# A change to a kernel

A Trainium2 kernel in Tile for eight cores. Each change is traced through the code before it is run; then its result is given, and at the end why.

## The inputs

From the reference program:

~~~python
kernel_name = 'mk_cond_resid_d4_seqx_r2_f6d737'
~~~

The reference program's inputs, by name, type and shape, before any split over the cores:

~~~text
x: bfloat16 [8, 512, 512]
cond_1024: bfloat16 [8, 512]
L0_cond_W_z: bfloat16 [512, 512]
L0_cond_U_z: bfloat16 [512, 512]
L0_cond_C_z: bfloat16 [512, 512]
L0_cond_b_z: bfloat16 [512]
L0_cond_W_r: bfloat16 [512, 512]
L0_cond_U_r: bfloat16 [512, 512]
L0_cond_C_r: bfloat16 [512, 512]
L0_cond_b_r: bfloat16 [512]
L0_cond_W: bfloat16 [512, 512]
L0_cond_U: bfloat16 [512, 512]
L0_cond_C: bfloat16 [512, 512]
L0_cond_b: bfloat16 [512]
L1_cond_conv_b: bfloat16 [512]
L1_cond_Wp: bfloat16 [512, 128]
L1_cond_bp: bfloat16 [128]
L1_cond_Ws: bfloat16 [512, 64]
L1_cond_bs: bfloat16 [64]
L1_cond_A_log: bfloat16 [64]
L1_cond_dt_log: bfloat16 [64]
L1_cond_Wo: bfloat16 [64, 512]
L1_cond_bo: bfloat16 [512]
L2_cond_W: bfloat16 [512, 1024]
L2_cond_b: bfloat16 [512]
L2_cond_alpha: bfloat16 [512]
L3_cond_base_up: bfloat16 [512, 512]
L3_cond_base_down: bfloat16 [512, 512]
L3_cond_ln_gamma: bfloat16 [512]
L3_cond_ln_beta: bfloat16 [512]
L3_cond_W1: bfloat16 [512, 512]
L3_cond_bias1: bfloat16 [512]
L3_cond_W2: bfloat16 [512, 16384]
L3_cond_bias2: bfloat16 [16384]
~~~

## The kernel

This version passes the check below.

~~~python
import math
from concourse import mybir
import concourse.bass as bass
from concourse.masks import make_identity
from concourse.kernels.custom_comms.mesh import tile_mesh_alltoall_device
AF = mybir.ActivationFunctionType
OP = mybir.AluOpType
BF = mybir.dt.bfloat16
F32 = mybir.dt.float32
AX = mybir.AxisListType
CORES = ("core_a", "core_b", "hbm")
GROUPS = [list(range(8))]
D, T, W, NW, P = 512, 512, 128, 4, 130
K0, K2, NJ = 3, 3, 3
TOL = 2.0 ** -7
def input_shard_spec():
    return {
        "x": (CORES, None, None),
        "L0_cond_C_r": (None, CORES),
        "L0_cond_C_z": (None, CORES),
        "L0_cond_C": (None, CORES),
        "L3_cond_W2": (None, CORES),
        "L3_cond_bias2": (CORES,),
    }
def kernel(tc, ins, outs):
    nc = tc.nc
    out = outs[0]
    V, S, G, PE, SP = nc.vector, nc.scalar, nc.gpsimd, nc.tensor, nc.sync
    I = {k: (v[:] if not isinstance(v, bass.AP) else v) for k, v in ins.items()}
    from contextlib import ExitStack
    with ExitStack() as st:
        cp = st.enter_context(tc.sbuf_pool(name="const", bufs=1))
        ep = st.enter_context(tc.sbuf_pool(name="big", bufs=1))
        hp_ = st.enter_context(tc.sbuf_pool(name="hst", bufs=2))
        wk = st.enter_context(tc.sbuf_pool(name="work", bufs=1))
        pg = st.enter_context(tc.psum_pool(name="pg", bufs=6))
        pm = st.enter_context(tc.psum_pool(name="pm", bufs=2))
        made = {}
        def ct(shape, dt, name):
            if name not in made:
                made[name] = cp.tile(shape, dt, name=name)
            return made[name]
        def psm():
            return pm.tile([128, 512], F32, name="m")
        def psg():
            return pg.tile([128, 512], F32, name="g")
        def mm(o, l, r, start=False, stop=False):
            PE.matmul(o, l, r, start=start, stop=stop, skip_group_check=True)
        def fl(t):
            return t[:].rearrange("p c t -> p (c t)")
        def row(v):
            return v.rearrange("(o e) -> o e", o=1)
        def split(v):
            return v.rearrange("(c p) e -> p c e", p=128)
        big = {}
        def half(slot, i, name):
            if slot not in big:
                big[slot] = ep.tile([128, 8, 512], BF, name=slot)
            v = big[slot][:, 4 * i:4 * i + 4, :]
            SP.dma_start(out=v, in_=split(I[name]))
            return v
        rows = ct([8, 512], BF, "rows")
        xn = ct([128, 4, 512], BF, "xn")
        Cs = ct([128, 3, 4, 2, 64], BF, "Cs")
        SP.dma_start(out=rows[:], in_=I["cond_1024"])
        SP.dma_start(out=xn[:], in_=split(I["x"][0]))
        for g, nm in enumerate(("L0_cond_C_r", "L0_cond_C_z", "L0_cond_C")):
            SP.dma_start(out=Cs[:, g, :, 0, :], in_=split(I[nm]))
        Wr = half("e0", 0, "L0_cond_W_r")
        Wz = half("e0", 1, "L0_cond_W_z")
        Wh = half("e1", 0, "L0_cond_W")
        Ur = half("e2", 0, "L0_cond_U_r")
        Uz = half("e2", 1, "L0_cond_U_z")
        Uh = half("e1", 1, "L0_cond_U")
        ident = ct([128, 128], BF, "ident")
        make_identity(nc, ident[:])
        vrow = ct([128, 3, 512], BF, "vrow")
        V.memset(vrow[:], 0.0)
        for g, nm in enumerate(("L0_cond_b_r", "L0_cond_b_z", "L0_cond_b")):
            G.dma_start(out=vrow[64:65, g, :], in_=row(I[nm]))
        rows2 = ct([6, 512], BF, "rows2")
        G.memset(rows2[:], 0.0)
        ones = ct([128, 128], BF, "ones")
        V.memset(ones[:], 1.0)
        brow = ct([128, 2, 512], BF, "brow")
        V.memset(brow[:], 0.0)
        Wsp = ct([128, 4, 128], BF, "Wsp")
        V.memset(Wsp[:], 0.0)
        Wop = ct([128, 512], BF, "Wop")
        V.memset(Wop[:], 0.0)
        xT = []
        def xtr(w):
            ps = psg()
            for dcs in range(4):
                mm(ps[:, dcs * 128:(dcs + 1) * 128], xn[:, w, dcs * 128:(dcs + 1) * 128], ident[:], start=dcs == 0, stop=dcs == 3)
            t = ct([128, 4, W], BF, f"xT{w}")
            S.copy(fl(t), ps[:])
            xT.append(t)
        vs = ct([128, 8, 4], BF, "vs")
        V.memset(vs[:], 0.0)
        vg = ct([128, 8, 4], BF, "vg")
        condT = ct([128, 4, 8], BF, "condT")
        cps = psm()
        for kc in range(4):
            mm(cps[:, kc * 8:kc * 8 + 8], rows[:, kc * 128:(kc + 1) * 128], ident[0:8, 0:8], start=kc == 0, stop=kc == 3)
        V.tensor_copy(fl(condT), cps[:, 0:32])
        for g in range(3):
            V.tensor_copy(Cs[:, g, :, 1, :], Cs[:, g, :, 0, :])
        vps = psm()
        for g in range(3):
            for kc in range(4):
                mm(vps[:, g * 8:g * 8 + 8], Cs[:, g, kc, :, :].rearrange("p a e -> p (a e)"), condT[:, kc, :],
                   start=(g == 0 and kc == 0), stop=kc == 3)
        vpv = vps[:, 0:24].rearrange("p (g b) -> p b g", g=3)
        V.tensor_copy(vs[:, :, 0:3], vpv)
        V.tensor_tensor(vs[64:128, :, 0:3], vpv[64:128], vs[64:128, :, 0:3], OP.subtract)
        tile_mesh_alltoall_device(tc, vg[:], vs[:], "R P S F -> S P R F", replica_groups=GROUPS)
        xtr(0)
        xtr(1)
        id2 = ct([128, 64], BF, "id2")
        V.tensor_tensor(id2[:], ident[:, 0:64], ident[:, 64:128], OP.add)
        for g in range(3):
            ps = psm()
            for r in range(8):
                mm(ps[0:1, r * 64:(r + 1) * 64], vg[:, r, g:g + 1], id2[:], start=r == 0, stop=r == 7)
            V.tensor_copy(vrow[0:1, g, :], ps[0:1, :])
            V.tensor_tensor(vrow[32:33, g, :], ps[0:1, :], vrow[0:1, g, :], OP.subtract)
        A0, B0 = [], []
        for w in range(NW):
            for lst, nm in ((A0, "A0"), (B0, "B0")):
                t = ct([128, 4, P], BF, f"{nm}_{w}")
                G.memset(t[:, :, 0:2], 0.0)
                lst.append(t)
        stats = ct([128, 4, NW], F32, "stats")
        def amax(i, w, src):
            V.tensor_reduce(stats[:, i, w:w + 1], src if i % 2 else src[:, 0:1, :], AX.XY, OP.max, apply_absolute_value=True)
        def xproj(ps, Wt, g, w):
            for m in range(4):
                sl = slice(m * 128, (m + 1) * 128)
                for kc in range(4):
                    mm(ps[:, sl], Wt[:, kc, sl], xT[w][:, kc, :], start=(m == 0 and kc == 0))
            for m in range(4):
                sl = slice(m * 128, (m + 1) * 128)
                mm(ps[:, sl], vrow[:, g, sl], ones[:], stop=True)
        def prop(ps, Ut, rhs):
            for m in range(4):
                sl = slice(m * 128, (m + 1) * 128)
                for kc in range(4):
                    mm(ps[:, sl], Ut[:, kc, sl], rhs(kc), stop=kc == 3)
        hst = {}
        s2 = lambda t: t[:, :, 2:P]
        s1 = lambda t: t[:, :, 1:P - 1]
        def wt_(nm, w, shape=(128, 4, W), dt=BF):
            return wk.tile(list(shape), dt, name=f"{nm}{w if nm in ('lh', 'u2') else w % 2}")
        def L0(w):
            pr, pz = psg(), psg()
            xproj(pr, Wr, 0, w)
            xproj(pz, Wz, 1, w)
            px = psm()
            xproj(px, Wh, 2, w)
            z = wt_("z", w)
            hh = wt_("hh", w)
            xh = wt_("xh", w, (128, 512))
            S.activation(fl(z), pz[:], AF.Sigmoid)
            S.activation(fl(hh), px[:], AF.Tanh)
            S.activation(s2(A0[w]), pz[:].rearrange("p (c t) -> p c t", c=4), AF.Sigmoid, scale=-1.0)
            S.copy(xh[:], px[:])
            hv = hp_.tile([128, 4, P], BF, name=f"h{w}")
            if w:
                G.tensor_copy(B0[w][:, :, 1:2], hst[w - 1][:, :, P - 1:P])
            V.tensor_tensor(s2(B0[w]), z[:], hh[:], OP.mult)
            V.tensor_tensor_scan(fl(hv), fl(A0[w]), fl(B0[w]), 0.0, OP.mult, OP.add)
            hst[w] = hv
            yield
            dl = hv
            for k in range(K0):
                hold = hst[w]
                prop(pr, Ur, lambda kc: dl[:, kc, 1:P - 1])
                r = wt_("r", w)
                S.activation(fl(r), pr[:], AF.Sigmoid)
                prop(pz, Uz, lambda kc: dl[:, kc, 1:P - 1])
                rh = wt_("rh", w)
                V.tensor_tensor(rh[:], r[:], s1(hold), OP.mult)
                z = wt_("z", w)
                S.activation(fl(z), pz[:], AF.Sigmoid)
                S.activation(s2(A0[w]), pz[:].rearrange("p (c t) -> p c t", c=4), AF.Sigmoid, scale=-1.0)
                ps = psm()
                mm(ps[:], ident[:], xh[:], start=True)
                prop(ps, Uh, lambda kc: rh[:, kc, :])
                hh = wt_("hh", w)
                S.activation(fl(hh), ps[:], AF.Tanh)
                if w:
                    G.tensor_copy(B0[w][:, :, 1:2], hst[w - 1][:, :, P - 1:P])
                V.tensor_tensor(s2(B0[w]), z[:], hh[:], OP.mult)
                hv = hp_.tile([128, 4, P], BF, name=f"h{w}")
                V.tensor_tensor_scan(fl(hv), fl(A0[w]), fl(B0[w]), 0.0, OP.mult, OP.add)
                hst[w] = hv
                if k < K0 - 1:
                    dl = wk.tile([128, 4, P], BF, name=f"d{w % 2}")
                    V.tensor_tensor(dl[:, :, 1:P], hv[:, :, 1:P], hold[:, :, 1:P], OP.subtract)
                    if k == K0 - 2:
                        amax(0, w, s2(dl))
                else:
                    dq = wt_("dq", w)
                    G.tensor_tensor(dq[:], s2(hv), s2(hold), OP.subtract)
                    amax(1, w, dq[:])
                yield
        Wp = ct([128, 4, 128], BF, "Wp")
        SP.dma_start(out=Wp[:], in_=split(I["L1_cond_Wp"]))
        SP.dma_start(out=Wsp[:, :, 0:64], in_=split(I["L1_cond_Ws"]))
        Wo_n = ct([64, 512], BF, "Wo_n")
        SP.dma_start(out=Wo_n[:], in_=I["L1_cond_Wo"])
        for nm, r, c0, n in (("L2_cond_alpha", 0, 0, 512), ("L3_cond_ln_gamma", 1, 0, 512),
                             ("L3_cond_ln_beta", 2, 0, 512), ("L1_cond_conv_b", 3, 0, 512),
                             ("L1_cond_bp", 4, 0, 128), ("L1_cond_A_log", 4, 128, 64),
                             ("L1_cond_dt_log", 4, 256, 64), ("L1_cond_bs", 4, 384, 64)):
            SP.dma_start(out=rows2[r:r + 1, c0:c0 + n], in_=row(I[nm]))
        SP.dma_start(out=Wop[64:65, :], in_=row(I["L1_cond_bo"]))
        SP.dma_start(out=brow[0:1, 0, :], in_=row(I["L2_cond_b"]))
        SP.dma_start(out=brow[0:1, 1, :], in_=row(I["L3_cond_bias1"]))
        rows3 = ct([8, 512], BF, "rows3")
        SP.dma_start(out=rows3[:], in_=I["cond_1024"])
        pid = SP.partition_id()
        ownrow = ct([1, 512], BF, "ownrow")
        SP.dma_start(out=ownrow[:], in_=I["cond_1024"][bass.ds(pid, 1), :])
        W2dh = []
        f0 = ep.tile([128, 8, 512], BF, name="f0")[:].rearrange("p a b -> p (a b)").rearrange("p (c e) -> p c e", c=4)
        for i in range(2):
            SP.dma_start(out=f0[:, 2 * i:2 * i + 2, :], in_=split(I["L2_cond_W"][i * 256:(i + 1) * 256, :]))
        f1 = ep.tile([128, 8, 512], BF, name="f1")
        W1 = f1[:, 0:4, :]
        SP.dma_start(out=W1, in_=split(I["L3_cond_W1"]))
        b2row = ct([1, 2048], BF, "b2row")
        SP.dma_start(out=b2row[:], in_=row(I["L3_cond_bias2"]))
        w2src = split(I["L3_cond_W2"])
        W2s = []
        for c in range(4):
            if c % 2 == 0:
                f2 = ep.tile([128, 8 * 516], BF, name=f"f{2 + c // 2}")
            W2s.append(f2[:, 2048 * (c % 2):2048 * (c % 2) + 2048])
            SP.dma_start(out=W2s[c], in_=w2src[:, c, :])
        Bdn = f1[:, 4:8, :]
        SP.dma_start(out=Bdn, in_=split(I["L3_cond_base_down"]))
        Bup = ct([128, 4, 512], BF, "Bup")
        SP.dma_start(out=Bup[:], in_=split(I["L3_cond_base_up"]))
        sm = ct([64, 4], F32, "sm")
        cols = ct([128, 4, 6], F32, "cols")
        crow = ct([128, 4, 1], BF, "crow")
        convb = ct([128, 4], BF, "convb")
        dec = ct([64, 1], F32, "dec")
        decB = ct([64, 2 * W], F32, "decB")
        Wpk = ct([128, 8, 4, 128], BF, "Wpk")
        biasP = ct([128, 1], F32, "biasP")
        tiny = ct([64, 4], F32, "tiny")
        yb = [ct([128, 2 * W], BF, f"yb{i}") for i in range(2)]
        def prepL1():
            cps = psm()
            for kc in range(4):
                mm(cps[:, kc * 8:kc * 8 + 6], rows2[:, kc * 128:(kc + 1) * 128], ident[0:6, 0:6], start=kc == 0, stop=True)
                mm(cps[:, kc * 8 + 6:kc * 8 + 7], ownrow[:, kc * 128:(kc + 1) * 128], ident[0:1, 0:1], stop=True)
            cv = cps[:, 0:32].rearrange("p (c n) -> p c n", c=4)
            V.tensor_copy(cols[:], cv[:, :, 0:6])
            V.tensor_copy(crow[:], cv[:, :, 6:7])
            V.tensor_copy(convb[:], cols[:, :, 3])
            S.activation(sm[:, 0:2], cols[0:64, 1:3, 4], AF.Softplus)
            S.activation(tiny[0:1, 0:1], sm[0:1, 0:1], AF.Sigmoid)
            V.tensor_copy(sm[:, 2:3], cols[0:64, 3, 4:5])
            V.tensor_tensor(dec[:], sm[:, 0:1], sm[:, 1:2], OP.mult)
            V.tensor_scalar(dec[:], dec[:], -1.0, 1.0, OP.mult, OP.add)
            V.tensor_scalar(decB[:, 0:W], ones[0:64, :], dec[:, 0:1], None, OP.mult)
            V.tensor_copy(decB[:, W:2 * W], decB[:, 0:W])
            V.tensor_scalar(Wop[0:64, :], Wo_n[:], sm[:, 1:2], None, OP.mult)
            yield
            for kc in range(4):
                V.tensor_tensor(Wpk[:, :, kc, :], Wp[:, kc:kc + 1, :].broadcast_to([128, 8, 128]),
                                condT[:, kc, :].rearrange("p (k o) -> p k o", o=1).broadcast_to([128, 8, 128]), OP.mult)
                yield
            bps = psm()
            for kc in range(4):
                mm(bps[:, 0:1], Wp[:, kc, :], convb[:, kc:kc + 1], start=kc == 0, stop=kc == 3)
            V.tensor_tensor(biasP[:], bps[:, 0:1], cols[:, 0, 4:5], OP.add)
            for t in yb:
                G.memset(t[:], 0.0)
                G.memset(t[64:65, :], 1.0)
            yield
        x1p, Ss, x2s = {}, {}, {}
        def L1(p):
            N = 2 * W
            x1 = ct([128, 4, 8 + N], BF, f"x1_{p}")
            if p:
                G.tensor_copy(x1[:, :, 0:8], x1p[p - 1][:, :, N:N + 8])
            else:
                G.memset(x1[:, :, 0:8], 0.0)
            for i in range(2):
                V.tensor_tensor(x1[:, :, 8 + i * W:8 + (i + 1) * W], xT[2 * p + i][:], s2(hst[2 * p + i]), OP.add)
            x1p[p] = x1
            ps = psm()
            for k in range(8):
                for kc in range(4):
                    mm(ps[:, 0:N], Wpk[:, k, kc, :], x1[:, kc, 1 + k:1 + k + N], start=(k == 0 and kc == 0), stop=(k == 7 and kc == 3))
            for kc in range(4):
                mm(ps[:, N:2 * N], Wsp[:, kc, :], x1[:, kc, 8:8 + N], stop=kc == 3)
            Bt = wk.tile([64, N], F32, name="Bt")
            S.activation(Bt[:], ps[0:64, 0:N], AF.Softplus, bias=biasP[0:64, 0:1])
            S.activation(tiny[0:1, 0:1], Bt[0:1, 0:1], AF.Sigmoid)
            Ct = wk.tile([64, N], F32, name="Ct")
            S.activation(Ct[:], ps[64:128, 0:N], AF.Tanh, bias=biasP[64:128, 0:1])
            bu = wk.tile([64, N], F32, name="bu")
            V.scalar_tensor_tensor(bu[:], ps[0:64, N:2 * N], sm[:, 2:3], Bt[:], OP.add, OP.mult)
            sc = ct([64, N], F32, f"sc{p}")
            V.tensor_tensor_scan(sc[:], decB[:], bu[:], Ss[p - 1][:, N - 1:N] if p else 0.0, OP.mult, OP.add)
            Ss[p] = sc
            y = yb[p % 2]
            V.tensor_tensor(y[0:64, :], Ct[:], sc[:], OP.mult)
            yield
            for i in range(2):
                po = psm()
                for m in range(4):
                    sl = slice(m * 128, (m + 1) * 128)
                    mm(po[:, sl], ident[:], x1[:, m, 8 + i * W:8 + (i + 1) * W], start=m == 0)
                    mm(po[:, sl], Wop[:, sl], y[:, i * W:(i + 1) * W], stop=True)
                x2 = ct([128, 4, W], BF, f"x2_{2 * p + i}")
                S.copy(fl(x2), po[:])
                x2s[2 * p + i] = x2
            yield
        WzT = ct([128, 4, 512], BF, "WzT")
        WhT = ct([128, 4, 512], BF, "WhT")
        lkc = ct([128, 4], F32, "lkc")
        leakB = ct([128, 4, W], BF, "leakB")
        def prepL2():
            for dst, off in ((WhT, 0), (WzT, 512)):
                for ec in range(4):
                    ps = psm()
                    for dc in range(4):
                        mm(ps[:, dc * 128:(dc + 1) * 128], f0[:, dc, off + ec * 128:off + (ec + 1) * 128], ident[:], start=dc == 0, stop=True)
                    S.copy(dst[:, ec, :], ps[:])
                    yield
            V.tensor_scalar(lkc[:], cols[:, :, 0], -1.0, 1.0, OP.mult, OP.add)
            for c in range(4):
                V.tensor_scalar(leakB[:, c, :], ones[:], lkc[:, c:c + 1], None, OP.mult)
            yield
        h2 = {}
        def gate_x(pt, x2):
            for m in range(4):
                sl = slice(m * 128, (m + 1) * 128)
                for kc in range(4):
                    mm(pt[:, sl], WzT[:, kc, sl], x2[:, kc, :], start=(m == 0 and kc == 0))
                mm(pt[:, sl], brow[:, 0, sl], ones[:], stop=True)
        def L2(w, E):
            x2 = x2s[w]
            pt = psg()
            gate_x(pt, x2)
            g = wt_("g2", w)
            S.activation(fl(g), pt[:], AF.Sigmoid)
            u = wt_("u2", w)
            V.tensor_tensor(u[:], g[:], x2[:], OP.mult)
            hb = ct([128, 4, P], BF, f"hb{w}")
            def setinit():
                G.tensor_copy(hb[:, :, 1:2], h2[w - 1][:, :, P - 1:P] if w else crow[:])
            setinit()
            S.activation(s2(hb), u[:], AF.Tanh)
            h2[w] = hb
            for j in range(NJ):
                lh = wt_("lh", w)
                E.tensor_tensor(lh[:], leakB[:], s1(hb), OP.mult)
                s = wt_("s_", w)
                V.tensor_tensor(s[:], lh[:], u[:], OP.add)
                S.activation(s2(hb), s[:], AF.Tanh)
                yield
            if w % 2:
                setinit()
            lh = wt_("lh", w)
            G.tensor_tensor(lh[:], leakB[:], s1(hb), OP.mult)
            yield
            dl = hb
            for k in range(K2):
                prop(pt, WhT, lambda kc: dl[:, kc, 1:P - 1])
                g = wt_("g2", w)
                S.activation(fl(g), pt[:], AF.Sigmoid)
                u = wt_("u2", w)
                V.tensor_tensor(u[:], g[:], x2[:], OP.mult)
                s = wt_("s_", w)
                V.tensor_tensor(s[:], lh[:], u[:], OP.add)
                y = wt_("y_", w)
                S.activation(fl(y), fl(s), AF.Tanh)
                q = wt_("q_", w)
                S.activation(fl(q), fl(y), AF.Square)
                V.tensor_tensor(s2(B0[w]), y[:], s2(hb), OP.subtract)
                q1 = wt_("q1_", w)
                V.tensor_scalar(q1[:], q[:], -1.0, 1.0, OP.mult, OP.add)
                V.tensor_tensor(s2(A0[w]), q1[:], leakB[:], OP.mult)
                if w:
                    G.tensor_tensor(B0[w][:, :, 1:2], h2[w - 1][:, :, P - 1:P], hb[:, :, 1:2], OP.subtract)
                else:
                    G.memset(B0[w][:, :, 1:2], 0.0)
                dl = wk.tile([128, 4, P], BF, name=f"dd{w % 2}")
                V.tensor_tensor_scan(fl(dl), fl(A0[w]), fl(B0[w]), 0.0, OP.mult, OP.add)
                if k >= K2 - 2:
                    amax(2 + k - (K2 - 2), w, s2(B0[w]))
                last = k == K2 - 1
                (V if last else G).tensor_tensor(hb[:, :, 1:P], hb[:, :, 1:P], dl[:, :, 1:P], OP.add)
                if not last:
                    lh = wt_("lh", w)
                    G.tensor_tensor(lh[:], leakB[:], s1(hb), OP.mult)
                yield
        cf = ct([8, 512], F32, "cf")
        st8 = ct([8, 8], F32, "st8")
        sq8 = ct([8, 512], F32, "sq8")
        cn = ct([8, 512], BF, "cn")
        cT = ct([128, 4, 8], BF, "cT")
        er = ct([128, 32], F32, "er")
        hT = ct([128, 4, 8], BF, "hT")
        hf = ct([128, 32], F32, "hf")
        wsb = xn[0:8].rearrange("p c e -> p (c e)").rearrange("p (r d) -> p r d", r=8)
        wt = ct([128, 4, 512], BF, "wt")
        De = ct([128, 4, 512], BF, "De")
        Ue = ct([128, 4, 512], BF, "Ue")
        def hyper():
            V.tensor_copy(cf[:], rows3[:])
            V.tensor_reduce(st8[:, 0:1], cf[:], AX.X, OP.add)
            V.tensor_scalar(st8[:, 1:2], st8[:, 0:1], 1.0 / 512, None, OP.mult)
            V.tensor_scalar(cf[:], cf[:], st8[:, 1:2], None, OP.subtract)
            V.tensor_tensor(sq8[:], cf[:], cf[:], OP.mult)
            V.tensor_reduce(st8[:, 2:3], sq8[:], AX.X, OP.add)
            V.tensor_scalar(st8[:, 3:4], st8[:, 2:3], 1.0 / 512, 1e-5, OP.mult, OP.add)
            G.memset(st8[:, 5:6], -0.5)
            G.tensor_tensor(st8[:, 4:5], st8[:, 3:4], st8[:, 5:6], OP.pow)
            V.tensor_scalar(cn[:], cf[:], st8[:, 4:5], None, OP.mult)
            ps = psm()
            for kc in range(4):
                mm(ps[:, kc * 8:kc * 8 + 8], cn[:, kc * 128:(kc + 1) * 128], ident[0:8, 0:8], start=kc == 0, stop=True)
            for kc in range(4):
                V.tensor_scalar(cT[:, kc, :], ps[:, kc * 8:kc * 8 + 8], cols[:, kc, 1:2], cols[:, kc, 2:3], OP.mult, OP.add)
            yield
            ps = psm()
            for m in range(4):
                sl = slice(m * 128, (m + 1) * 128)
                for kc in range(4):
                    mm(ps[:, m * 8:m * 8 + 8], W1[:, kc, sl], cT[:, kc, :], start=(m == 0 and kc == 0))
                mm(ps[:, m * 8:m * 8 + 8], brow[:, 1, sl], ones[:, 0:8], stop=True)
            S.activation(er[:], ps[:, 0:32], AF.Erf, scale=1 / math.sqrt(2))
            V.scalar_tensor_tensor(hf[:], er[:], 1.0, ps[:, 0:32], OP.add, OP.mult)
            V.tensor_scalar(fl(hT), hf[:], 0.5, None, OP.mult)
            yield
            for q in range(4):
                ps = psm()
                for kc in range(4):
                    rhs = W2s[kc].rearrange("p (d r) -> p r d", r=8)[:, 2 * q:2 * q + 2, :]
                    mm(ps[0:8, :].rearrange("p (r d) -> p r d", r=2), hT[:, kc, :], rhs, start=kc == 0)
                rhs = b2row[:].rearrange("p (d r) -> p r d", r=8)[:, 2 * q:2 * q + 2, :]
                mm(ps[0:8, :].rearrange("p (r d) -> p r d", r=2), ones[0:1, 0:8], rhs, stop=True)
                S.copy(wsb[:, 2 * q:2 * q + 2, :], ps[0:8, :].rearrange("p (r d) -> p r d", r=2))
                yield
            wd_in = nc.dram_tensor("wd_in", [8, 8, 256], BF)
            wd_out = nc.dram_tensor("wd_out", [8, 8, 256], BF)
            SP.dma_start(out=wd_in[:], in_=wsb)
            tile_mesh_alltoall_device(tc, wd_out[:].rearrange("s r d -> (s r d)"), wd_in[:].rearrange("s r d -> (s r d)"),
                                      "R (S c) -> S (R c)", replica_groups=GROUPS)
            G.memset(wt[:], 0.0)
            for q in range(4):
                SP.dma_start(out=wt[0:8, q, :].rearrange("r (s d) -> r s d", s=2),
                             in_=wd_out[2 * q:2 * q + 2, :, :].rearrange("s r d -> r s d"))
            yield
            for m in range(4):
                sl = slice(m * 128, (m + 1) * 128)
                ps = psm()
                mm(ps[:], ident[:], Bdn[:, m, :], start=True)
                mm(ps[:], wt[:, 2, sl], wt[:, 3, :], stop=True)
                S.copy(De[:, m, :], ps[:])
                ps = psm()
                mm(ps[:], wt[:, 1, sl], wt[:, 0, :], start=True)
                for kc in range(4):
                    mm(ps[:, kc * 128:(kc + 1) * 128], Bup[:, kc, sl], ident[:], stop=True)
                S.mul(Ue[:, m, :], ps[:], 0.5)
                yield
        evs = {}
        def ev_tiles(ws):
            for w in ws:
                if w < 2:
                    evs[w] = ep.tile([128, 8, 512], BF, name=f"f{w}")[:]
                else:
                    n = 516 if w == NW - 1 else 512
                    evs[w] = ep.tile([128, 8 * 516], BF, name=f"f{w}")[:, 0:8 * n].rearrange("p (r f) -> p r f", r=8)
            return [evs[w] for w in ws]
        def L3(w, E, cc, sem):
            x3 = wt_("x3", w)
            E.tensor_tensor(x3[:], x2s[w][:], s2(h2[w]), OP.add)
            ps = psg()
            for m in range(4):
                sl = slice(m * 128, (m + 1) * 128)
                for kc in range(4):
                    mm(ps[:, sl], De[:, kc, sl], x3[:, kc, :], start=(m == 0 and kc == 0), stop=kc == 3)
            e = wt_("e3", w, (128, 512))
            S.activation(e[:], ps[:], AF.Erf, scale=1 / math.sqrt(2))
            mid = wt_("mid", w)
            V.scalar_tensor_tensor(fl(mid), e[:], 1.0, ps[:], OP.add, OP.mult)
            po = psg()
            for l in range(4):
                mm(po[:], mid[:, l, :], Ue[:, l, :], start=l == 0)
            for m in range(4):
                mm(po[:, m * 128:(m + 1) * 128], x3[:, m, :], ident[:], stop=True)
            n = 516 if w == NW - 1 else 512
            ob = wt_(f"ob{n}", w, (128, n))
            S.copy(ob[:, 0:512], po[:])
            if w == NW - 1:
                V.tensor_reduce(ob[:, 512:516], stats[:], AX.X, OP.max)
            inc = cc.remote_dma_broadcast_einops(evs[w], ob[:], remote_sem=sem, repeat="R p f -> S p R f")
            cc.wait_inc(sem, inc, acquire=[evs[w]])
            SP.dma_start(out=out[:, w * W:(w + 1) * W, :].rearrange("r t f -> t r f"), in_=evs[w][:, :, 0:512])
        def gather(ws, E):
            with tc.collective(replica_groups=GROUPS, shared_outs=ev_tiles(ws), sems=len(ws)) as cc:
                for i, w in enumerate(ws):
                    L3(w, E, cc, cc.sems[i])
        def run(*gens):
            gens = list(gens)
            while gens:
                for g in list(gens):
                    try:
                        next(g)
                    except StopIteration:
                        gens.remove(g)
        def chain(*fs):
            for f in fs:
                yield from f()
        def both(*fs):
            gens = [f() for f in fs]
            while gens:
                for g in list(gens):
                    try:
                        next(g)
                    except StopIteration:
                        gens.remove(g)
                yield
        def steps(g, n=1):
            for _ in range(n):
                next(g, None)
        p1, p2, hy = prepL1(), prepL2(), hyper()
        a, b = L0(0), L0(1)
        steps(a)
        steps(b)
        xtr(2)
        xtr(3)
        for k in range(K0):
            steps(a)
            steps(b)
            steps(p1, 3)
            steps(p2, 3)
        steps(a)
        steps(b)
        run(p1, p2)
        c, d = L0(2), L0(3)
        e = chain(lambda: L1(0), lambda: both(lambda: L2(0, G), lambda: L2(1, V)))
        steps(c)
        steps(e, 2)
        steps(d)
        steps(hy, 2)
        for k in range(K0):
            steps(c)
            steps(e)
            steps(d)
            steps(e)
            steps(hy, 2)
        run(c, d)
        run(L1(1))
        run(hy)
        f = both(lambda: L2(2, V), lambda: L2(3, V))
        steps(f, 2)
        run(e)
        steps(f, 2)
        gather((0, 1), G)
        run(f)
        gather((2, 3), V)
        gm = ct([128, 4], BF, "gm")
        V.tensor_reduce(gm[:], evs[NW - 1][:, :, 512:516].rearrange("p r c -> p c r"), AX.X, OP.max)
        ps = psm()
        for i in range(4):
            mm(ps[0:1, i * 128:(i + 1) * 128], gm[:, i:i + 1], ident[:], start=i == 0, stop=True)
        mx = ct([1, 2, 2], F32, "mx")
        V.tensor_reduce(mx[:].rearrange("p a b -> p (a b)"), ps[0:1, :].rearrange("p (c t) -> p c t", c=4), AX.X, OP.max)
        ck = ct([1, 4, 2], F32, "ck")
        V.tensor_tensor(ck[:, 0, :], mx[:, :, 0], mx[:, :, 1], OP.subtract)
        V.tensor_scalar(ck[:, 0, :], ck[:, 0, :], TOL, None, OP.mult)
        V.tensor_tensor(ck[:, 1, :], mx[:, :, 1], mx[:, :, 1], OP.mult)
        V.tensor_tensor(ck[:, 2, :], ck[:, 1, :], ck[:, 0, :], OP.is_le)
        bad = ct([1, 1], mybir.dt.int32, "bad")
        V.tensor_reduce(ck[:, 3, 0:1], ck[:, 2, :], AX.X, OP.add)
        V.tensor_scalar(bad[:], ck[:, 3, 0:1], -1.0, 2.0, OP.mult, OP.add)
        flag = nc.values_load(bad[0:1, 0:1], min_val=0, max_val=2)
        with tc.If(flag > 0):
            big.clear()
            fWr, fWz = half("e0", 0, "L0_cond_W_r"), half("e0", 1, "L0_cond_W_z")
            fWh, fUh = half("e1", 0, "L0_cond_W"), half("e1", 1, "L0_cond_U")
            fUr, fUz = half("e2", 0, "L0_cond_U_r"), half("e2", 1, "L0_cond_U_z")
            for w in range(NW):
                hs = hp_.tile([128, 4, P], BF, name=f"h{w}")
                G.memset(hs[:], 0.0)
                if w:
                    G.tensor_copy(hs[:, :, 1:2], hst[w - 1][:, :, P - 1:P])
                hst[w] = hs
                with tc.For_i(0, W, 1):
                    pr, pz = psg(), psg()
                    xproj(pr, fWr, 0, w)
                    prop(pr, fUr, lambda kc: hs[:, kc, 1:P - 1])
                    xproj(pz, fWz, 1, w)
                    prop(pz, fUz, lambda kc: hs[:, kc, 1:P - 1])
                    r, z, z1, rh, hh = (wt_(nm, w) for nm in ("r", "z", "dq", "rh", "hh"))
                    S.activation(fl(r), pr[:], AF.Sigmoid)
                    S.activation(fl(z), pz[:], AF.Sigmoid)
                    S.activation(fl(z1), pz[:], AF.Sigmoid, scale=-1.0)
                    V.tensor_tensor(rh[:], r[:], s1(hs), OP.mult)
                    ps = psm()
                    xproj(ps, fWh, 2, w)
                    prop(ps, fUh, lambda kc: rh[:, kc, :])
                    S.activation(fl(hh), ps[:], AF.Tanh)
                    V.tensor_tensor(hh[:], z[:], hh[:], OP.mult)
                    V.tensor_tensor(z1[:], z1[:], s1(hs), OP.mult)
                    V.tensor_tensor(s2(hs), z1[:], hh[:], OP.add)
            run(L1(0))
            run(L1(1))
            for w in range(NW):
                hs = ct([128, 4, P], BF, f"hb{w}")
                G.memset(hs[:], 0.0)
                G.tensor_copy(hs[:, :, 1:2], h2[w - 1][:, :, P - 1:P] if w else crow[:])
                h2[w] = hs
                with tc.For_i(0, W, 1):
                    pt = psg()
                    gate_x(pt, x2s[w])
                    prop(pt, WhT, lambda kc: hs[:, kc, 1:P - 1])
                    g, lh = wt_("g2", w), wt_("lh", w)
                    S.activation(fl(g), pt[:], AF.Sigmoid)
                    V.tensor_tensor(lh[:], leakB[:], s1(hs), OP.mult)
                    V.tensor_tensor(g[:], g[:], x2s[w][:], OP.mult)
                    V.tensor_tensor(lh[:], lh[:], g[:], OP.add)
                    S.activation(s2(hs), lh[:], AF.Tanh)
            gather((0, 1), V)
            gather((2, 3), V)
~~~

## The check

Each version is built for the chip and then run in the instruction-level simulator with its race detector on. The run must end, and the outputs must be finite and agree with the reference within bounds. A version can fail by a data race, a semaphore race, a deadlock, NaN or inf, wrong values, a read of memory that it has not written, or a refusal by the build. The simulator fills memory that was never written with NaN and refuses most reads of bytes that still belong to an earlier tile. Tile gives a tile its slot at its first write; tiles of one tag take their slots in the order in which the code first writes them, while other ready work may be reordered; a deadlock over slots is found when the kernel is built.

## Change 1, to the kernel above

~~~diff
--- before.py
+++ after.py
@@ -53,41 +53,38 @@
         def split(v):
             return v.rearrange("(c p) e -> p c e", p=128)
         big = {}
+        gate = []
+        def load(eng, dst, src):
+            d = eng.dma_start(out=dst, in_=src)
+            for g in gate:
+                cls = mybir.DependencyClass.NoSync if eng is G else mybir.DependencyClass.Sync
+                tc.add_manual_dep(d.ins, g.name, mybir.DependencyInfo(cls, mybir.DependencyReason.DATA),
+                                  reason="the exchange goes ahead of the loads")
         def half(slot, i, name):
             if slot not in big:
                 big[slot] = ep.tile([128, 8, 512], BF, name=slot)
             v = big[slot][:, 4 * i:4 * i + 4, :]
-            SP.dma_start(out=v, in_=split(I[name]))
+            load(SP, v, split(I[name]))
             return v
         rows = ct([8, 512], BF, "rows")
         xn = ct([128, 4, 512], BF, "xn")
-        Cs = ct([128, 3, 4, 2, 64], BF, "Cs")
+        Cs = ct([128, 3, 4, 64], BF, "Cs")
         SP.dma_start(out=rows[:], in_=I["cond_1024"])
+        for g, nm in enumerate(("L0_cond_C_r", "L0_cond_C_z", "L0_cond_C")):
+            SP.dma_start(out=Cs[:, g, :, :], in_=split(I[nm]))
         SP.dma_start(out=xn[:], in_=split(I["x"][0]))
-        for g, nm in enumerate(("L0_cond_C_r", "L0_cond_C_z", "L0_cond_C")):
-            SP.dma_start(out=Cs[:, g, :, 0, :], in_=split(I[nm]))
         Wr = half("e0", 0, "L0_cond_W_r")
         Wz = half("e0", 1, "L0_cond_W_z")
-        Wh = half("e1", 0, "L0_cond_W")
-        Ur = half("e2", 0, "L0_cond_U_r")
-        Uz = half("e2", 1, "L0_cond_U_z")
-        Uh = half("e1", 1, "L0_cond_U")
         ident = ct([128, 128], BF, "ident")
         make_identity(nc, ident[:])
-        vrow = ct([128, 3, 512], BF, "vrow")
+        vrow = ct([128, 512], BF, "vrow")
         V.memset(vrow[:], 0.0)
+        vs = ct([128, 8, 4], BF, "vs")
+        V.memset(vs[:], 0.0)
         for g, nm in enumerate(("L0_cond_b_r", "L0_cond_b_z", "L0_cond_b")):
-            G.dma_start(out=vrow[64:65, g, :], in_=row(I[nm]))
-        rows2 = ct([6, 512], BF, "rows2")
-        G.memset(rows2[:], 0.0)
+            G.dma_start(out=vrow[64 + g:65 + g, :], in_=row(I[nm]))
         ones = ct([128, 128], BF, "ones")
         V.memset(ones[:], 1.0)
-        brow = ct([128, 2, 512], BF, "brow")
-        V.memset(brow[:], 0.0)
-        Wsp = ct([128, 4, 128], BF, "Wsp")
-        V.memset(Wsp[:], 0.0)
-        Wop = ct([128, 512], BF, "Wop")
-        V.memset(Wop[:], 0.0)
         xT = []
         def xtr(w):
             ps = psg()
@@ -96,35 +93,51 @@
             t = ct([128, 4, W], BF, f"xT{w}")
             S.copy(fl(t), ps[:])
             xT.append(t)
-        vs = ct([128, 8, 4], BF, "vs")
-        V.memset(vs[:], 0.0)
         vg = ct([128, 8, 4], BF, "vg")
         condT = ct([128, 4, 8], BF, "condT")
-        cps = psm()
-        for kc in range(4):
-            mm(cps[:, kc * 8:kc * 8 + 8], rows[:, kc * 128:(kc + 1) * 128], ident[0:8, 0:8], start=kc == 0, stop=kc == 3)
-        V.tensor_copy(fl(condT), cps[:, 0:32])
+        with tc.collective(replica_groups=GROUPS, shared_outs=[vg[:]], sems=1) as cc:
+            cps = psm()
+            for kc in range(4):
+                mm(cps[:, kc * 8:kc * 8 + 8], rows[:, kc * 128:(kc + 1) * 128], ident[0:8, 0:8], start=kc == 0, stop=kc == 3)
+            V.tensor_copy(fl(condT), cps[:, 0:32])
+            vps = psm()
+            for g in range(3):
+                for kc in range(4):
+                    mm(vps[:, g * 8:g * 8 + 8], Cs[:, g, kc:kc + 1, :].broadcast_to([128, 2, 64]), condT[:, kc, :],
+                       start=(g == 0 and kc == 0), stop=kc == 3)
+            vpv = vps[:, 0:24].rearrange("p (g b) -> p b g", g=3)
+            V.tensor_copy(vs[:, :, 0:3], vpv)
+            V.tensor_tensor(vs[64:128, :, 0:3], vpv[64:128], vs[64:128, :, 0:3], OP.subtract)
+            inc = cc.remote_dma_broadcast_einops(vg[:], vs[:], remote_sem=cc.sems[0], rearrange="R P S F -> S P R F")
+            gate.append(cc.last_trigger.ins)
+            cc.wait_inc(cc.sems[0], inc, acquire=[vg[:]])
+        Wh = half("e1", 0, "L0_cond_W")
+        Ur = half("e2", 0, "L0_cond_U_r")
+        Uz = half("e2", 1, "L0_cond_U_z")
+        Uh = half("e1", 1, "L0_cond_U")
+        id2 = ct([128, 64], BF, "id2")
+        V.tensor_tensor(id2[:], ident[:, 0:64], ident[:, 64:128], OP.add)
+        sel3 = ct([128, 3], BF, "sel3")
+        V.tensor_tensor(sel3[:], ident[:, 0:3], ident[:, 32:35], OP.add)
+        V.tensor_tensor(sel3[:], sel3[:], ident[:, 64:67], OP.add)
+        selg = ct([128, 3, W], BF, "selg")
         for g in range(3):
-            V.tensor_copy(Cs[:, g, :, 1, :], Cs[:, g, :, 0, :])
-        vps = psm()
-        for g in range(3):
-            for kc in range(4):
-                mm(vps[:, g * 8:g * 8 + 8], Cs[:, g, kc, :, :].rearrange("p a e -> p (a e)"), condT[:, kc, :],
-                   start=(g == 0 and kc == 0), stop=kc == 3)
-        vpv = vps[:, 0:24].rearrange("p (g b) -> p b g", g=3)
-        V.tensor_copy(vs[:, :, 0:3], vpv)
-        V.tensor_tensor(vs[64:128, :, 0:3], vpv[64:128], vs[64:128, :, 0:3], OP.subtract)
-        tile_mesh_alltoall_device(tc, vg[:], vs[:], "R P S F -> S P R F", replica_groups=GROUPS)
+            V.tensor_copy(selg[:, g, :], sel3[:, g:g + 1].broadcast_to([128, W]))
         xtr(0)
         xtr(1)
-        id2 = ct([128, 64], BF, "id2")
-        V.tensor_tensor(id2[:], ident[:, 0:64], ident[:, 64:128], OP.add)
-        for g in range(3):
-            ps = psm()
-            for r in range(8):
-                mm(ps[0:1, r * 64:(r + 1) * 64], vg[:, r, g:g + 1], id2[:], start=r == 0, stop=r == 7)
-            V.tensor_copy(vrow[0:1, g, :], ps[0:1, :])
-            V.tensor_tensor(vrow[32:33, g, :], ps[0:1, :], vrow[0:1, g, :], OP.subtract)
+        ps = psm()
+        for r in range(8):
+            mm(ps[0:3, r * 64:(r + 1) * 64], vg[:, r, 0:3], id2[:], start=r == 0, stop=r == 7)
+        V.tensor_copy(vrow[0:3, :], ps[0:3, :])
+        V.tensor_tensor(vrow[32:35, :], ps[0:3, :], vrow[0:3, :], OP.subtract)
+        rows2 = ct([6, 512], BF, "rows2")
+        G.memset(rows2[:], 0.0)
+        brow = ct([128, 2, 512], BF, "brow")
+        V.memset(brow[:], 0.0)
+        Wsp = ct([128, 4, 128], BF, "Wsp")
+        V.memset(Wsp[:], 0.0)
+        Wop = ct([128, 512], BF, "Wop")
+        V.memset(Wop[:], 0.0)
         A0, B0 = [], []
         for w in range(NW):
             for lst, nm in ((A0, "A0"), (B0, "B0")):
@@ -141,7 +154,7 @@
                     mm(ps[:, sl], Wt[:, kc, sl], xT[w][:, kc, :], start=(m == 0 and kc == 0))
             for m in range(4):
                 sl = slice(m * 128, (m + 1) * 128)
-                mm(ps[:, sl], vrow[:, g, sl], ones[:], stop=True)
+                mm(ps[:, sl], vrow[:, sl], selg[:, g, :], stop=True)
         def prop(ps, Ut, rhs):
             for m in range(4):
                 sl = slice(m * 128, (m + 1) * 128)
@@ -206,43 +219,43 @@
                     amax(1, w, dq[:])
                 yield
         Wp = ct([128, 4, 128], BF, "Wp")
-        SP.dma_start(out=Wp[:], in_=split(I["L1_cond_Wp"]))
-        SP.dma_start(out=Wsp[:, :, 0:64], in_=split(I["L1_cond_Ws"]))
+        load(SP, Wp[:], split(I["L1_cond_Wp"]))
+        load(SP, Wsp[:, :, 0:64], split(I["L1_cond_Ws"]))
         Wo_n = ct([64, 512], BF, "Wo_n")
-        SP.dma_start(out=Wo_n[:], in_=I["L1_cond_Wo"])
+        load(SP, Wo_n[:], I["L1_cond_Wo"])
         for nm, r, c0, n in (("L2_cond_alpha", 0, 0, 512), ("L3_cond_ln_gamma", 1, 0, 512),
                              ("L3_cond_ln_beta", 2, 0, 512), ("L1_cond_conv_b", 3, 0, 512),
                              ("L1_cond_bp", 4, 0, 128), ("L1_cond_A_log", 4, 128, 64),
                              ("L1_cond_dt_log", 4, 256, 64), ("L1_cond_bs", 4, 384, 64)):
-            SP.dma_start(out=rows2[r:r + 1, c0:c0 + n], in_=row(I[nm]))
-        SP.dma_start(out=Wop[64:65, :], in_=row(I["L1_cond_bo"]))
-        SP.dma_start(out=brow[0:1, 0, :], in_=row(I["L2_cond_b"]))
-        SP.dma_start(out=brow[0:1, 1, :], in_=row(I["L3_cond_bias1"]))
+            load(G, rows2[r:r + 1, c0:c0 + n], row(I[nm]))
+        load(G, Wop[64:65, :], row(I["L1_cond_bo"]))
+        load(G, brow[0:1, 0, :], row(I["L2_cond_b"]))
+        load(G, brow[0:1, 1, :], row(I["L3_cond_bias1"]))
         rows3 = ct([8, 512], BF, "rows3")
-        SP.dma_start(out=rows3[:], in_=I["cond_1024"])
+        load(SP, rows3[:], I["cond_1024"])
         pid = SP.partition_id()
         ownrow = ct([1, 512], BF, "ownrow")
-        SP.dma_start(out=ownrow[:], in_=I["cond_1024"][bass.ds(pid, 1), :])
+        load(SP, ownrow[:], I["cond_1024"][bass.ds(pid, 1), :])
         W2dh = []
         f0 = ep.tile([128, 8, 512], BF, name="f0")[:].rearrange("p a b -> p (a b)").rearrange("p (c e) -> p c e", c=4)
         for i in range(2):
-            SP.dma_start(out=f0[:, 2 * i:2 * i + 2, :], in_=split(I["L2_cond_W"][i * 256:(i + 1) * 256, :]))
+            load(SP, f0[:, 2 * i:2 * i + 2, :], split(I["L2_cond_W"][i * 256:(i + 1) * 256, :]))
         f1 = ep.tile([128, 8, 512], BF, name="f1")
         W1 = f1[:, 0:4, :]
-        SP.dma_start(out=W1, in_=split(I["L3_cond_W1"]))
+        load(SP, W1, split(I["L3_cond_W1"]))
         b2row = ct([1, 2048], BF, "b2row")
-        SP.dma_start(out=b2row[:], in_=row(I["L3_cond_bias2"]))
+        load(SP, b2row[:], row(I["L3_cond_bias2"]))
         w2src = split(I["L3_cond_W2"])
         W2s = []
         for c in range(4):
             if c % 2 == 0:
                 f2 = ep.tile([128, 8 * 516], BF, name=f"f{2 + c // 2}")
             W2s.append(f2[:, 2048 * (c % 2):2048 * (c % 2) + 2048])
-            SP.dma_start(out=W2s[c], in_=w2src[:, c, :])
+            load(SP, W2s[c], w2src[:, c, :])
         Bdn = f1[:, 4:8, :]
-        SP.dma_start(out=Bdn, in_=split(I["L3_cond_base_down"]))
+        load(SP, Bdn, split(I["L3_cond_base_down"]))
         Bup = ct([128, 4, 512], BF, "Bup")
-        SP.dma_start(out=Bup[:], in_=split(I["L3_cond_base_up"]))
+        load(SP, Bup[:], split(I["L3_cond_base_up"]))
         sm = ct([64, 4], F32, "sm")
         cols = ct([128, 4, 6], F32, "cols")
         crow = ct([128, 4, 1], BF, "crow")
@@ -588,6 +601,7 @@
         flag = nc.values_load(bad[0:1, 0:1], min_val=0, max_val=2)
         with tc.If(flag > 0):
             big.clear()
+            gate.clear()
             fWr, fWz = half("e0", 0, "L0_cond_W_r"), half("e0", 1, "L0_cond_W_z")
             fWh, fUh = half("e1", 0, "L0_cond_W"), half("e1", 1, "L0_cond_U")
             fUr, fUz = half("e2", 0, "L0_cond_U_r"), half("e2", 1, "L0_cond_U_z")
~~~

### Trace

1. The diff, hunk by hunk.
 - `gate = []` and `load(eng, dst, src)` are new. `load` issues a DMA and adds one manual edge per entry of `gate`. `half` now uses it.
 - `Cs` goes from `[128,3,4,2,64]` to `[128,3,4,64]`. Its loads precede that of `xn`.
 - `Wh`, `Ur`, `Uz`, `Uh` move below the exchange.
 - `vrow` goes from `[128,3,512]` to `[128,512]`, with biases in rows 64 to 66. The memsets of `rows2`, `brow`, `Wsp`, `Wop` move down, and that of `vs` moves up.
 - `tile_mesh_alltoall_device` on `vg`/`vs` becomes an open `tc.collective` with one semaphore. Its trigger enters `gate`.
 - `sel3` and `selg` are new. Three PSUM groups for the gates become one group on `ps[0:3]`.
 - `xproj` multiplies `vrow[:, sl]` by `selg[:, g, :]`.
 - Later loads go through `load`. The small rows move from SP to G.
 - `gate.clear()` is added inside the If.

2. `load`. While `gate` is empty the loop runs zero times, so `Wr` and `Wz` get no edge. After `gate.append(cc.last_trigger.ins)` each load gets one edge, Sync from SP and NoSync from G. The call has the form `tc.add_manual_dep(from_inst, to_inst.name, DependencyInfo(...), reason=...)`, with the DMA first and the trigger's name second, so the DMA follows the trigger. Names: `G`, `tc` and `mybir` exist, and `gate` is never rebound (`gate_x` and `gather` are other names). The inner `g` is local to `load`. The attribute `cc.last_trigger` is on unseen code.

3. Can the new edges form a cycle? The trigger needs `vs`, which needs `vps`, which needs `condT` and `Cs`. Those need `rows`, the three `Cs` loads and `ident`. The `rows` and `Cs` loads are plain `SP.dma_start` without an edge, and `ident` is made on chip. Nothing upstream of the trigger is a gated load. Peers need only that `vg` is free, and `vg` has no earlier writer. On SP the first gated load, `Wh`, is written after every load the trigger needs, and a reordering still respects the data edges. Its wait on the trigger is therefore met on every core. `wait_inc` needs every peer's trigger, and each peer's trigger is independent of its own gated loads. No cycle.

4. Could the NoSync class on G leave a data hazard unguarded? That edge only fixes queue position after the trigger. The data hazards of `load(G, rows2[...])` are with `G.memset(rows2[:], 0.0)`, and of `Wop` and `brow` with V memsets. All three memsets stand above these loads in the text, and Tile tracks write-after-write itself. `Wsp[:, :, 0:64]` from SP likewise follows its memset. Closed. These loads are plain copies, which the Trainium skill allows on GpSimd through software descriptor generation.

5. Slots. `half("e1", 0, ...)` for `Wh` creates slot `e1`, and `Uh` takes half 1 from `big`. Slot `e2` has `Ur` and `Uz`. Each tag has a single tile before the If, so the new order changes no slot wait. In the If, `big.clear()` makes new tiles and `gate.clear()` precedes the first `half`, so no edge crosses from the block to an old instruction.

6. `Cs` as stationary. The operand is `Cs[:, g, kc:kc+1, :].broadcast_to([128, 2, 64])`: 128 partitions, then step 0 count 2, then step 1 count 64. That gives 128 columns, where column a*64+e reads `Cs[:, g, kc, e]`. The old operand was the same 128 columns after a copy of half 0 into half 1, so output partitions 0-63 and 64-127 again hold the same values. Is the shape legal? The partition comes from dim 0 and the later dims are element steps inside the row. The SBUF page of the Trainium skill gives an operand one start address and step/count pairs, up to four dims, and a step of 0 fits. Fast weight load concerns a column step, and step 0 lies in the printed range. The builder's own check of a 3-D stationary operand is not printed. A moderate doubt stays here.

7. PSUM group on `vps`. `start` holds only at g=0, kc=0. That clears the bank's bits on all four quadrants. Columns 8-15 and 16-23 find clear bits at kc=0, overwrite, then add for kc=1..3. Twelve matmuls, 24 columns, and `vpv` reads 0:24. Correct.

8. `vs`. The memset covers all 8x4 elements, so column 3 is zero. The copy fills columns 0-2, and the subtract on partitions 64-127 gives the residual; it has one PSUM input and one SBUF input. `vs` is then the source of `remote_dma_broadcast_einops(vg[:], vs[:], ..., rearrange="R P S F -> S P R F")`, the string the old call took. Source `[P, S=8, F=4]` goes to `[P, R=8, F=4]` on rank S. The later `gather` uses the same method with `repeat=`. Whether `rearrange` is handled the same way is in unseen code, but the shapes fit.

9. Is `vg` guarded? `shared_outs=[vg[:]]` declares it, `wait_inc(cc.sems[0], inc, acquire=[vg[:]])` precedes the first read `vg[:, r, 0:3]`, and the semaphore is used once. All 8 sources fill `vg[:, 0..7, :]`, so no element is unwritten. `vs` is never rewritten, so an outgoing read cannot race.

10. The gate sum. For each r, stationary `[128,3]` and moving `id2` `[128,64]` give `ps[0:3, r*64:(r+1)*64]`, so r=0 covers 0-63, r=3 covers 192-255, r=7 covers 448-511. `start` only at r=0 clears quadrant 0 of the bank; later r overwrite clear columns. Row g of `ps` is high plus residual part for gate g, as in the old loop. `vrow[0:3]` takes the rounded value and `vrow[32:35]` the remainder. Starts at partitions 0 and 32 are quadrant starts, as for the old rows 0 and 32. The subtract reads PSUM and SBUF both from partition 0.

11. `selg`. `ident[:, 0:3] + ident[:, 32:35] + ident[:, 64:67]` has ones in column g at rows g, 32+g, 64+g, and zeros elsewhere. The three column sets are disjoint, so every entry is 0 or 1, exact in bf16. The matmul with `vrow[:, sl]` then gives `vrow[g]+vrow[32+g]+vrow[64+g]`: value, remainder, bias. For g=2 those are rows 2, 34, 66, and row 66 is written by `vrow[64 + g:65 + g, :]` at g=2. Unused rows are zero by the V memset, so no NaN enters. `sl` spans 0..511 of the 512-wide tile. `selg[:, g, :]` is `[128,128]`, matching `ones`.
 The in-place `sel3` add reads and writes identical elements; Tile supplies the wait between the V instructions.

12. DMA against V on `vrow`: G writes rows 64-66, V writes 0-2 and 32-34. Disjoint apart from the memset, which is tracked.

13. Reordered definitions. `rows2`, `brow`, `Wsp`, `Wop` are all defined before their loads and before `prepL1`. `ones` is still set before `xproj`. `tile_mesh_alltoall_device` is still imported for `hyper`. Space: `Cs` falls from 3072 to 1536 bytes and `vrow` from 3072 to 1024, against 768 for `selg` and a small `sel3`. Total falls.

14. PSUM tags. `m` sees `cps`, `vps`, then one `ps` instead of three. Each has its last reader before the third allocation is needed, and the collective encloses only `cps` and `vps`, both finished by V. No slot deadlock.

15. Weighing. No certain fault was found. What remains is possible refusal at the 3-D step-0 stationary operand, and unseen handling of `last_trigger` and `rearrange`. The riskiest new access is the PE read of `vg`, closed by `cc.wait_inc(cc.sems[0], inc, acquire=[vg[:]])`. The forecast is a pass, with build refusal as the main alternative.

Verdict before the run: it passes the check (chance of passing: 77 in 100).

### Result

The version was refused by the build.

~~~text
AssertionError: matmul: the stationary operand (lhsT) lowers to [[768, 128], [0, 2], [1, 64]], which must be a [K, M] pattern with exactly one free dimension (got 3 dims including the partition dim); slice or rearrange lhsT so its free dims merge (the compiler back end: "RHS AP can only have one free dimension")
~~~

## Trying a fix

The message rejects the lhsT of the `vps` matmul, a point that step 6 left in doubt. `[768, 128]` is the row of `Cs` (3*4*64 elements) over 128 partitions, and `[0, 2], [1, 64]` come from `Cs[:, g, kc:kc + 1, :].broadcast_to([128, 2, 64])`. A step of 0 and a step of 1 cannot merge, so two free dimensions remain where one is allowed. The change removed the second half of `Cs` and put the broadcast in its place. A repair must give the stationary operand exactly one free dimension. Restoring the stored pair gives `[1, 128]` in the form that already passed; two matmuls into partitions 0-63 and 64-127 would also do, but each half would need its own `start`. The other stationary operands printed have one free dimension.

~~~diff
--- before.py
+++ after.py
@@ -69,8 +69,8 @@
         rows = ct([8, 512], BF, "rows")
         xn = ct([128, 4, 512], BF, "xn")
-        Cs = ct([128, 3, 4, 64], BF, "Cs")
+        Cs = ct([128, 3, 4, 2, 64], BF, "Cs")
         SP.dma_start(out=rows[:], in_=I["cond_1024"])
         for g, nm in enumerate(("L0_cond_C_r", "L0_cond_C_z", "L0_cond_C")):
-            SP.dma_start(out=Cs[:, g, :, :], in_=split(I[nm]))
+            SP.dma_start(out=Cs[:, g, :, 0, :], in_=split(I[nm]))
         SP.dma_start(out=xn[:], in_=split(I["x"][0]))
         Wr = half("e0", 0, "L0_cond_W_r")
@@ -101,8 +101,10 @@
                 mm(cps[:, kc * 8:kc * 8 + 8], rows[:, kc * 128:(kc + 1) * 128], ident[0:8, 0:8], start=kc == 0, stop=kc == 3)
             V.tensor_copy(fl(condT), cps[:, 0:32])
+            for g in range(3):
+                V.tensor_copy(Cs[:, g, :, 1, :], Cs[:, g, :, 0, :])
             vps = psm()
             for g in range(3):
                 for kc in range(4):
-                    mm(vps[:, g * 8:g * 8 + 8], Cs[:, g, kc:kc + 1, :].broadcast_to([128, 2, 64]), condT[:, kc, :],
+                    mm(vps[:, g * 8:g * 8 + 8], Cs[:, g, kc, :, :].rearrange("p a e -> p (a e)"), condT[:, kc, :],
                        start=(g == 0 and kc == 0), stop=kc == 3)
             vpv = vps[:, 0:24].rearrange("p (g b) -> p b g", g=3)
~~~

Each stationary operand becomes 128 contiguous elements of a row of 1536, as in the version that passed. The three copies depend only on the ungated `Cs` loads, so no cycle arises. `Cs` takes 3072 bytes again, but `vrow` still saves 2048 against 768 for `selg`, so space falls. The refusal may have hidden a later fault in `cc.last_trigger`, the manual edges or `rearrange=`, which rest on unprinted code; that is the main risk. Chance of passing: 80 in 100.

The patched version passed the check.

The run confirms that the stored pair in `Cs` is accepted, and that `cc.last_trigger`, the manual edges and `rearrange=` pass the check; the patched version was not run on a chip. The fault is cured with no order beyond the data edges of three copies. Given up are the smaller `Cs`, 1536 bytes per partition, and the removal of its copies. The alternative with two matmuls was not tried.

## Why change 1 failed

The rule comes from the build: a matmul's stationary operand must be a `[K, M]` pattern with exactly one free dimension. Two free dims of more than one element each merge only if the outer step equals the inner step times the inner count, here 1 times 64, and this broadcast gives an outer step of 0. Before the change the second copy stood in memory 64 elements after the first, so `rearrange("p a e -> p (a e)")` merged the two dims, which protected these lines.

On a chip. The build refuses this version, so no program exists and nothing reaches a chip.

The trace in hindsight. Step 6 went wrong. It derived the pattern correctly ("step 0 count 2, then step 1 count 64"), then called it fitting because the SBUF page allows an operand several step/count pairs. That is the general encoding, not the build's rule for a matmul's stationary operand. Its remark on fast weight load, that "step 0 lies in the printed range", did not bear on the number of dims.

The printed code gave the hint. The earlier kernel spent a second half of `Cs` and a `V.tensor_copy` per gate, and flattened the pair. Every other lhsT there, such as `Ut[:, kc, sl]` or `x3[:, m, :]`, also has one free dim. The moving side, by contrast, takes `rhs` with two free dims in `hyper`.

Step 15 ranked this refusal as the main alternative but still forecast a pass. Its other open points, `last_trigger` and `rearrange`, held in the run. Step 13's 1536 bytes saved on `Cs` is not kept by the patched version.

To carry over. When a change replaces a stored copy by a broadcast in a matmul's stationary operand, write out its step/count pairs and check that the free dims merge into one; a step of 0 ahead of a contiguous run does not.
